# A change to a kernel

A Trainium2 kernel in raw Bass. Each change is traced through the code before it is run; then its result is given, and at the end why.

## The inputs

The reference program's inputs, by name, type and shape:

~~~text
L0_attn_a_x: float32 [1, 2048, 128]
L0_attn_a_W_qkv: float32 [128, 384]
L0_attn_a_q_scale: float32 [128]
L0_attn_a_k_scale: float32 [128]
L0_attn_a_W_out: float32 [128, 128]
L0_attn_b_key_w: float32 [128, 128]
L0_attn_b_key_b: float32 [128]
L0_attn_b_vq_w: float32 [256, 128]
L0_attn_b_out_w: float32 [128, 128]
L0_attn_b_out_b: float32 [128]
L0_ffn_W_r: float32 [128, 128]
L0_ffn_W_k: float32 [128, 128]
L0_ffn_W_v: float32 [128, 128]
L0_ffn_mu_r: float32 [128]
L0_ffn_mu_k: float32 [128]
L1_attn_a_Wq: float32 [128, 128]
L1_attn_a_Wk: float32 [128, 128]
L1_attn_a_Wv: float32 [128, 128]
L1_attn_a_Wo: float32 [128, 128]
L1_attn_a_gn_w: float32 [128]
L1_attn_a_gn_b: float32 [128]
L1_attn_b_Wq: float32 [128, 128]
L1_attn_b_Wk: float32 [128, 128]
L1_attn_b_Wv: float32 [128, 128]
L1_attn_b_Wo: float32 [128, 128]
L1_attn_b_gamma: float32 [128]
L1_attn_b_beta: float32 [128]
L1_attn_b_Wg1: float32 [128, 8]
L1_attn_b_Wg2: float32 [8, 128]
L1_ffn_gate_w: float32 [128, 8]
L1_ffn_w1: float32 [8, 128, 512]
L1_ffn_w2: float32 [8, 512, 128]
L1_ffn_w3: float32 [8, 128, 512]
~~~

## The kernel

This version passes the check below. Parts that the changes do not touch are left out, as marked.

~~~python
import concourse.bass as bass
from concourse import mybir
from contextlib import ExitStack
FP32 = mybir.dt.float32
BF16 = mybir.dt.bfloat16
U32 = mybir.dt.uint32
ACT = mybir.ActivationFunctionType
ALU = mybir.AluOpType
AX = mybir.AxisListType
T = 2048
D = 128
H = 16
HD = D // H
P = 128
NT = T // P
# ... lines 16 to 18 left out
E = 8
F = 512
NF = F // P
TOP = 2
ST = TOP * NT + E - 1
# ... lines 24 to 31 left out
C_IDENT = 0
# ... lines 33 to 37 left out
C_QMASK = C_RANK + E
# ... lines 39 to 42 left out
WEIGHTS = [("qkv", 3 * D), ("wout", D), ("wr", D), ("wk", D), ("wv", D), ("hk", D), ("hv", D), ("hq", D), ("ho", D),
           ("rq", D), ("rk", D), ("rv", D), ("ro", D), ("lq", D), ("lk", D), ("lv", D), ("lo", D), ("lg1", HD),
           ("gate", E)]
VECTORS = ["q_scale", "k_scale", "key_b", "mu_r", "mu_k", "gn_w", "gn_b", "gamma", "beta"]
LOADS = 1 + len(WEIGHTS) + len(VECTORS)
def build(nc, io):
    ctx = ExitStack()
    with ctx:
        def sb(name, shape, dt=FP32):
            return ctx.enter_context(nc.sbuf_tensor(name, shape, dt))
        stage_sems = []
        def sem(name):
            stage_sems.append(nc.alloc_semaphore(name=name))
            return stage_sems[-1]
# ... lines 57 to 75 left out
        w1 = sb("w1", [P, E, F])
        w3 = sb("w3", [P, E, F])
        w2 = sb("w2", [P, E, NF, D])
# ... lines 79 to 81 left out
        arena = sb("arena", [P, 24 * 1024 + 8])
        ps = ctx.enter_context(nc.psum_tensor("ps", [P, 8, CH], FP32))
        ident = cst[:, C_IDENT:C_IDENT + P]
        pick = cst[:, C_PICK:C_PICK + HD * P].rearrange("p (e m) -> p e m", e=HD)
        head_mean = cst[:, C_HEAD:C_HEAD + P]
        rank = cst[:, C_RANK:C_RANK + E]
# ... lines 88 to 92 left out
        slots = [nc.dram_tensor(f"slots{i}", [ST * P, ROW], FP32, kind="Internal").ap() for i in range(2)]
        results = [nc.dram_tensor(f"results{i}", [(TOP * NT + ST) * P, D], FP32, kind="Internal").ap() for i in range(2)]
        slots_cleared = ctx.enter_context(nc.semaphore("slots_cleared"))
        EMPTY1 = E * F // ROW
        empty = [(0, EMPTY1, w2[:].rearrange("p e f d -> p (e f d)")[:, 0:EMPTY1 * ROW].rearrange("p (s c) -> p s c", c=ROW)),
                 (EMPTY1, ST, arena[:, 11 * NT * D:11 * NT * D + (ST - EMPTY1) * ROW].rearrange("p (s c) -> p s c", c=ROW))]
        loaded = ctx.enter_context(nc.semaphore("loaded"))
        moe_loaded = ctx.enter_context(nc.semaphore("moe_loaded"))
# ... lines 101 to 107 left out
        class Norm:
# ... lines 109 to 116 left out
            def vector(self, dve, after=lambda g: None):
# ... lines 118 to 125 left out
                nc.vector.tensor_tensor(sq, diff, diff, ALU.mult)
                nc.vector.tensor_scalar(mean, mean, 0.5, None, ALU.mult)
                link(nc.vector.tensor_scalar(m2, m2, 1.0 / D, self.eps, ALU.mult, ALU.add))
                nc.vector.scalar_tensor_tensor(out=var, in0=sq, scalar=0.25, in1=m2, op0=ALU.mult,
                                               op1=ALU.add).then_inc(self.var_ready, 1)
                for g in range(n // 4):
                    dve.wait_ge(self.rstd_ready, g + 1)
                    for t in range(4 * g, 4 * g + 4):
                        ins = nc.vector.tensor_scalar(self.dst[:, t, :], self.src[:, t, :], small[:, 0, t:t + 1],
                                                      small[:, 5, t:t + 1], ALU.subtract, ALU.mult)
# ... lines 136 to 142 left out
            def tensor(self, pe, groups=None):
                for g in groups or range(self.n // 4):
# ... lines 145 to 147 left out
                    for i in range(4):
                        ins = nc.tensor.transpose(ps[:, self.banks[g % 2], i * P:(i + 1) * P],
                                                  self.dst[:, 4 * g + i, :], ident)
                    ins.then_inc(self.turned, 1)
            def scalar(self, act, groups=None):
                for g in groups or range(self.n // 4):
                    act.wait_ge(self.turned, g + 1)
                    nc.scalar.copy(xT[:, g * CH:(g + 1) * CH], ps[:, self.banks[g % 2], :]).then_inc(self.out, 1)
# ... lines 156 to 216 left out
        def softmax_attention():
# ... lines 218 to 229 left out
            with ExitStack() as mem:
                def own(name, shape, dt=FP32):
                    return mem.enter_context(nc.sbuf_tensor(name, shape, dt))
                spare = w1[:].rearrange("p e f -> p (e f)")
# ... lines 234 to 236 left out
                vg = w3[:].rearrange("p e f -> p (e f)").rearrange("p (b t j m) -> p b t j m", b=2, t=NT, j=GH)
# ... lines 238 to 251 left out
                with nc.Block() as block:
                    @block.vector
                    def _(dve):
                        norm.vector(dve)
                        dve.wait_ge(tables_loaded, 32)
                        nc.vector.tensor_copy(identb, ident)
                        nc.vector.tensor_copy(cstb[:, P:3 * P], cst[:, C_QMASK:C_QMASK + 2 * P])
                        dve.wait_ge(empty_zeroed, len(empty))
                        for a, b, dst in empty:
                            nc.vector.tensor_scalar(dst[:, :, D].bitcast(U32), count[:, TOP * NT + a:TOP * NT + b], float(P), row_number,
                                                    ALU.mult, ALU.add).then_inc(empty_ready, 1)
# ... lines 263 to 269 left out
                        nc.vector.tensor_scalar(qscaled[:], col["q_scale"], float(HD) ** -0.5, None, ALU.mult).then_inc(scaled, 1)
# ... lines 271 to 301 left out
                    def _(act):
                        norm.scalar(act)
                        for t in range(NT):
                            act.wait_ge(projected, t + 1)
                            nc.scalar.copy(qk.rearrange("p (s t) d -> p s t d", s=2)[:, :, t, :],
# ... lines 307 to 327 left out
                with nc.Block() as block:
# ... lines 329 to 361 left out
                    def _(act):
                        act.wait_ge(scaled, 1)
                        def take_mid(g):
                            s, o = g // NC, slice(g % NC * CH, (g % NC + 1) * CH)
                            act.wait_ge(rest_ready, g + 1)
                            nc.scalar.copy(parts[:, s, 1, o], rest[:, s, o]).then_inc(mid, 1)
                        for g in range(2 * NC):
# ... lines 369 to 373 left out
                            nc.scalar.copy(parts[:, s, 0, o], feat[:, s, o]).then_inc(high, 1)
# ... lines 375 to 424 left out
                ST, S, O = 0, 4, 7
                DEPTH = 3
                with nc.Fori(0, 2) as i:
                    with nc.Block() as block:
# ... lines 429 to 456 left out
                        def keep_values(dve, k):
# ... lines 458 to 463 left out
                            for t in range(TPC):
                                ins = nc.vector.tensor_tensor(
                                    ctxt[:, c * TPC + t, bass.ds(i * (2 * GH * HD) + b * GH * HD, GH * HD)].rearrange("p (j d) -> p j d", j=GH),
                                    o[:, t, :, 0:HD],
                                    rec[:, k % 2, t].rearrange("p (j a) -> p j a", a=1).to_broadcast([P, GH, HD]), ALU.mult)
# ... lines 469 to 505 left out
                        def _(pe):
# ... lines 507 to 527 left out
                            def scores(u, j):
# ... lines 529 to 535 left out
                                ins = nc.tensor.matmul(ps[:, ST + j, off:CH], Ks[b][:, j, kt * P:(kt + 1) * P],
                                                       Qs[b][:, j, c * CH + off:(c + 1) * CH], start=True, stop=not diagonal)
                                if diagonal:
                                    ins = nc.tensor.matmul(ps[:, ST + j, off:off + P], identb, kmask, start=False, stop=True)
# ... lines 540 to 551 left out
                            for what, n, *j in PLAN:
# ... lines 553 to 563 left out
                                if what == "turn values":
                                    pe.wait_ge(o_out, n + 1)
                                    m = free_bank(what, n)
                                    for t in range(TPC):
                                        ins = nc.tensor.transpose(ps[:, S + m % DEPTH, t * P:(t + 1) * P],
                                                                  osb[:, n % 2, t * P:(t + 1) * P], ident)
                                    ins.then_inc(ring_ready, 1)
                        @block.scalar
                        def _(act):
                            for what, n, *j in PLAN:
                                if what == "scores":
# ... lines 575 to 578 left out
                                    nc.scalar.activation(probs[:, n % 2, j[0], off:CH], ps[:, ST + j[0], off:CH],
                                                         ACT.Exp).then_inc(exp_done, 1)
                                if what == "values":
                                    k = UNIT[n][0]
                                    if n + 1 == u0[k + 1]:
# ... lines 584 to 586 left out
                                        nc.scalar.copy(osb[:, k % 2, :], ps[:, O, :]).then_inc(o_out, 1)
# ... lines 588 to 593 left out
        def project_out(name, src, weight, source_norm):
            turned = sem(name + "_turned")
            copied = sem(name + "_copied")
            product = sem(name + "_product")
            added = sem(name + "_added")
            with nc.Block() as block:
                @block.sync
                def _(sp):
                    sp.dma_start(w1[:], io["w1"].rearrange("e h f -> h e f")).then_inc(moe_loaded, 16)
                    sp.dma_start(w3[:], io["w3"].rearrange("e h f -> h e f")).then_inc(moe_loaded, 16)
                    sp.dma_start(w2[:], io["w2"].rearrange("e (t f) h -> f e t h", f=P)).then_inc(moe_loaded, 16)
                @block.tensor
                def _(pe):
                    def turn(g):
                        if g >= 2:
                            pe.wait_ge(copied, g - 1)
                        for t in range(TPC):
                            ins = nc.tensor.transpose(ps[:, g % 2, t * P:(t + 1) * P], src[:, g * TPC + t, :], ident)
# ... lines 612 to 614 left out
                    for g in range(NC):
                        pe.wait_ge(copied, g + 1)
# ... lines 617 to 625 left out
                def _(act):
                    for g in range(NC):
                        act.wait_ge(turned, g + 1)
                        nc.scalar.copy(xT[:, g * CH:(g + 1) * CH], ps[:, g % 2, :]).then_inc(copied, 1)
# ... lines 630 to 637 left out
        def channel_mix(name):
# ... lines 639 to 656 left out
            with nc.Block() as block:
                @block.vector
                def _(dve):
                    norm.vector(dve)
                    for c in range(NC):
                        o = slice(c * CH, (c + 1) * CH)
                        dve.wait_ge(differed, c + 1)
                        nc.vector.scalar_tensor_tensor(out=xk[:, o], in0=diff[:, o], scalar=col["mu_k"], in1=xt[:, o],
                                                       op0=ALU.mult, op1=ALU.add)
                        nc.vector.scalar_tensor_tensor(out=xr[:, o], in0=diff[:, o], scalar=col["mu_r"], in1=xt[:, o],
                                                       op0=ALU.mult, op1=ALU.add).then_inc(mixed_r, 1)
                    for c in range(NC):
# ... lines 669 to 672 left out
                        nc.vector.tensor_tensor(rv[:, o], ps[:, 6 + c % 2, :], r[:, o], ALU.mult).then_inc(gated, 1)
# ... lines 674 to 721 left out
        def linear_attention(name, kind):
            wq, wk, wv = {"gated": ("hq", "hk", "hv"), "retention": ("rq", "rk", "rv"), "lightning": ("lq", "lk", "lv")}[kind]
            at = [0]
            def take(words):
                at[0] += words
                return arena[:, at[0] - words:at[0]]
            q = take(2 * CH).rearrange("p (b t) -> p b t", b=2)
            k = take(2 * CH).rearrange("p (b t) -> p b t", b=2)
            dec = take(2 * CH).rearrange("p (b t) -> p b t", b=2)
            vs = take(2 * CH).rearrange("p (b t) -> p b t", b=2)
            upd = take(2 * CH).rearrange("p (b t) -> p b t", b=2)
            SB, ZB = HD + 4, HD
            LAG = 4
            state = take(SB * CH).rearrange("p (b t) -> p b t", b=SB)
            z = take(ZB * CH).rearrange("p (b t) -> p b t", b=ZB)
            vrep = take(HD * P).rearrange("p (e h d) -> p e h d", e=HD, h=H)
            orep = take(HD * P).rearrange("p (e m) -> p e m", e=HD)
            y = take(T)
            gate = take(T)
            g1 = take(2 * CH)[0:HD, :].rearrange("p (b t) -> p b t", b=2)
            negb = take(1)
            VB = 4
            vd = take(VB * CH).rearrange("p (b t) -> p b t", b=VB)
# ... lines 745 to 774 left out
            with nc.Block() as block:
                @block.gpsimd
                def _(pool):
                    norm.gpsimd(pool)
                    wvT = w[wv][:].rearrange("p (h e) -> p h e", e=HD)
                    if kind == "gated":
                        nc.gpsimd.tensor_scalar(negb, col["key_b"], -1.0, None, ALU.mult).then_inc(negb_ready, 1)
                    for e in range(HD):
                        nc.gpsimd.tensor_copy(vrep[:, e], wvT[:, :, e:e + 1].to_broadcast([P, H, HD])).then_inc(rep_ready, 1)
                    for n in range(NC * HD):
# ... lines 785 to 789 left out
                        nc.gpsimd.tensor_tensor(z[:, n % ZB, :], state[:, n % SB, :], q[:, c % 2, :], ALU.mult).then_inc(z_ready, 1)
# ... lines 791 to 805 left out
                def _(dve):
                    norm.vector(dve)
                    def update(n):
# ... lines 809 to 823 left out
                        nc.vector.tensor_tensor(upd[:, n % 2, :], v_in, k[:, n // HD % 2, :], ALU.mult).then_inc(upd_ready, 1)
                    update(0)
                    for n in range(NC * HD):
# ... lines 827 to 836 left out
                        nc.vector.tensor_tensor_scan(
                            out=state[:, n % SB, :], data0=a, data1=upd[:, n % 2, :],
                            initial=0.0 if c == 0 else state[:, (n - HD) % SB, CH - 1:CH],
                            op0=ALU.mult, op1=ALU.add).then_inc(scanned, 1)
# ... lines 841 to 849 left out
                def copy_out(act, c):
                    act.wait_ge(z_used, (c + 1) * HD)
                    nc.scalar.copy(y[:, c * CH:(c + 1) * CH], ps[:, 6 + c % 2, :]).then_inc(sum_out, 1)
                @block.scalar
                def _(act):
                    def take_kq(c):
# ... lines 856 to 864 left out
                        elif kind == "retention":
                            nc.scalar.copy(k[:, c % 2, :], pk).then_inc(kq_out, 1)
                        else:
                            nc.scalar.activation(k[:, c % 2, :], pk, ACT.Silu).then_inc(kq_out, 1)
                        act.wait_ge(kq_ready, 2 * c + 2)
                        pq = ps[:, 3, :]
                        if kind == "gated":
                            nc.scalar.copy(q[:, c % 2, :], pq).then_inc(kq_out, 1)
                        elif kind == "retention":
                            nc.scalar.mul(q[:, c % 2, :], pq, float(HD) ** -0.5).then_inc(kq_out, 1)
                        else:
                            nc.scalar.activation(q[:, c % 2, :], pq, ACT.Silu).then_inc(kq_out, 1)
# ... lines 877 to 879 left out
                    for n in range(NC * HD):
                        c, e = n // HD, n % HD
                        if kind == "lightning" and n in by_pe:
# ... lines 883 to 886 left out
                            nc.scalar.activation(vs[:, m % 2, :], ps[:, 4 + m % 2, :], ACT.Silu).then_inc(v_out, 1)
                        if e == 1 and c + 1 < NC:
# ... lines 889 to 891 left out
                            nc.scalar.activation(v_full[:, c % 2, :], ps[:, 0, :],
                                                 ACT.Silu if kind == "lightning" else ACT.Copy).then_inc(v_full_out, 1)
                        if e == 2 and kind == "lightning":
                            act.wait_ge(g_ready, c + 1)
                            nc.scalar.copy(g1[:, c % 2, :], ps[0:HD, 1, :]).then_inc(g_out, 1)
                        if e == 3 and kind == "lightning":
                            act.wait_ge(gate_ready, c + 1)
                            nc.scalar.copy(gate[:, c * CH:(c + 1) * CH], ps[:, 1, :]).then_inc(gate_out, 1)
# ... lines 900 to 984 left out
        def retention_out(name, y, z):
# ... lines 986 to 999 left out
            with nc.Block() as block:
                @block.vector
                def _(dve):
# ... lines 1003 to 1007 left out
                    link(nc.vector.tensor_tensor(dev[:, 1:2], dev[:, 0:1], dev[:, 0:1], ALU.mult))
# ... lines 1009 to 1012 left out
                    link(nc.vector.tensor_tensor(sc[:, 3:4], sc[:, 2:3], col["gn_w"], ALU.mult))
                    for c in range(NC):
                        o = slice(c * CH, (c + 1) * CH)
                        nc.vector.tensor_scalar(yn[:, o], y[:, o], sc[:, 0:1], sc[:, 3:4], ALU.subtract, ALU.mult).then_inc(scaled, 1)
# ... lines 1017 to 1046 left out
        def lightning_out(name, y, gate):
# ... lines 1048 to 1051 left out
            added = sem(name + "_added")
            with nc.Block() as block:
                @block.vector
                def _(dve):
                    norm.vector(dve)
                    for c in range(NC):
                        o = slice(c * CH, (c + 1) * CH)
                        dve.wait_ge(norm.turned, c + 1)
                        nc.vector.tensor_scalar(xT[:, o], ps[:, c % 2, :], col["gamma"], col["beta"], ALU.mult, ALU.add).then_inc(norm.out, 1)
                    for c in range(NC):
                        x_statistics(dve, added, c - 1)
                        dve.wait_ge(product, c + 1)
                        xs = x[:, c * TPC:(c + 1) * TPC, :].rearrange("p t d -> p (t d)")
                        nc.vector.tensor_tensor(xs, ps[:, 2 + c % 2, :], xs, ALU.add).then_inc(added, 1)
                    x_statistics(dve, added, NC - 1)
                @block.scalar
                def _(act):
                    for c in range(NC):
                        o = slice(c * CH, (c + 1) * CH)
                        nc.scalar.activation(gate[:, o], gate[:, o], ACT.Sigmoid).then_inc(gate_ready, 1)
                @block.gpsimd
                def _(pool):
                    norm.gpsimd(pool)
                    for c in range(NC):
                        o = slice(c * CH, (c + 1) * CH)
                        pool.wait_ge(norm.out, c + 1)
                        pool.wait_ge(gate_ready, c + 1)
                        nc.gpsimd.tensor_tensor(xT[:, o], xT[:, o], gate[:, o], ALU.mult).then_inc(gated, 1)
                @block.tensor
                def _(pe):
                    norm.tensor(pe)
                    for c in range(NC):
                        pe.wait_ge(gated, c + 1)
                        if c >= 2:
                            pe.wait_ge(added, c - 1)
                        for t in range(TPC):
                            ins = nc.tensor.matmul(ps[:, 2 + c % 2, t * P:(t + 1) * P],
                                                   xT[:, c * CH + t * P:c * CH + (t + 1) * P], w["lo"][:], start=True, stop=True)
                        ins.then_inc(product, 1)
        def experts(name, slot_rows, result_rows, last):
            at = [0]
            def take(words):
                at[0] += words
                return arena[:, at[0] - words:at[0]]
            lg, l2, eq, oh1, oh2, ex, msk, t0, place = (take(NT * E).rearrange("p (t e) -> p t e", e=E) for _ in range(9))
            both = take(NT * E).rearrange("p (t e) -> p t e", e=E)
            m1, m2, mx, s1, s2 = (take(NT).rearrange("p (t a) -> p t a", a=1) for _ in range(5))
            carry, tot, upto = (take(NT * E).rearrange("p (e t) -> p e t", e=E) for _ in range(3))
            over = take(E * NT).rearrange("p (e t) -> p e t", e=E)
            tiles, tiles_upto, first_slot, ones8 = (take(E) for _ in range(4))
            before = take(P)
            ones = take(P)
            passed = take(ST * E).rearrange("p (s e) -> p s e", e=E)
            expert_f = take(ST)
            expert_of = take(ST).bitcast(U32)
            spot = take(TOP * NT).rearrange("p (k t) -> p k t", k=TOP)
            slot_of = take(TOP * NT).bitcast(U32).rearrange("p (k t) -> p k t", k=TOP)
            sent = take(TOP * NT * ROW).rearrange("p (k t c) -> p k t c", k=TOP, t=NT)
# ... lines 1110 to 1117 stand in the diff
            takes = back.rearrange("p b t s -> p (b t s)").rearrange("p (b t s) -> p b t s", b=2, t=NT)
            near, apart, seat = take(NT), take(NT), take(NT)
            norm = Norm(name, x, sent[:, 0, :, 0:D], NT, 1e-5)
# ... lines 1121 to 1129 stand in the diff
            y_back = [sem(f"{name}_y_back{g}") for g in range(NC)]
            x_stored = sem(name + "_x_stored")
            gate32 = take(P // NC)
            logitsT = take(CH)
            weights_ready, second_weighted = sem(name + "_weights_ready"), sem(name + "_second_weighted")
            gate_ready, logits_out = sem(name + "_gate_ready"), sem(name + "_logits_out")
            x_added = sem(name + "_x_added")
            with nc.Block() as block:
                @block.vector
                def _(dve):
                    nc.vector.memset(ones, 1.0)
                    nc.vector.memset(ones8, 1.0)
                    nc.vector.tensor_scalar(before, cst[:, C_QMASK:C_QMASK + P], 0.0, None, ALU.is_lt)
                    nc.vector.tensor_scalar(sent[:, :, :, D].bitcast(U32), count[:, 0:TOP * NT].rearrange("p (k t) -> p k t", k=TOP),
                                            float(P), row_number, ALU.mult, ALU.add)
                    nc.vector.tensor_scalar(carry, count[:, 0:NT].rearrange("p (a t) -> p a t", a=1).to_broadcast([P, E, NT]),
                                            0.0, None, ALU.is_gt)
                    norm.vector(dve)
                    link = Chain(dve, link_sem)
                    def wide(a):
                        return a.to_broadcast([P, NT, E])
                    def per_expert(a):
                        return a.rearrange("p (a e) -> p a e", a=1).to_broadcast([P, NT, E])
                    def first_max(src, m, onehot):
                        link(nc.vector.tensor_reduce(out=m[:, :, 0], in_=src, axis=AX.X, op=ALU.max))
                        link(nc.vector.tensor_tensor(eq, src, wide(m), ALU.is_equal))
                        link(nc.vector.tensor_tensor(eq, eq, per_expert(rank), ALU.mult))
                        link(nc.vector.tensor_reduce(out=mx[:, :, 0], in_=eq, axis=AX.X, op=ALU.max))
                        link(nc.vector.tensor_tensor(onehot, eq, wide(mx), ALU.is_equal))
                    def multiplier(k, src, m, s):
                        link(nc.vector.scalar_tensor_tensor(out=msk, in0=lg, scalar=-1.0, in1=lg, op0=ALU.mult, op1=ALU.max))
                        link(nc.vector.tensor_tensor(msk, msk, wide(m), ALU.max))
                        link(nc.vector.tensor_tensor(t0, wide(m), lg, ALU.subtract))
                        link(nc.vector.scalar_tensor_tensor(out=msk, in0=msk, scalar=0.02, in1=t0, op0=ALU.mult, op1=ALU.is_ge))
                        nc.vector.tensor_tensor(t0, src, wide(m), ALU.subtract).then_inc(exp_in, 1)
                        dve.wait_ge(exp_out, k)
                        link(nc.vector.tensor_tensor(ex, ex, msk, ALU.mult))
                        link(nc.vector.tensor_reduce(out=s[:, :, 0], in_=ex, axis=AX.X, op=ALU.add))
                        nc.vector.reciprocal(s, s).then_inc(weights_ready, 1)
                        dve.wait_ge(weights_ready, k)
                    dve.wait_ge(logits, 1)
                    nc.vector.tensor_copy(logitsT, ps[:, 2, :]).then_inc(logits_out, 1)
                    dve.wait_ge(logits, 2)
                    link(nc.vector.tensor_copy(lg.rearrange("p (c t) e -> p c t e", c=NC),
                                               ps[:, 3, :].rearrange("p (t c m) -> p c t m", t=TPC, c=NC)[:, :, :, 0:E]))
                    first_max(lg, m1, oh1)
                    link(nc.vector.scalar_tensor_tensor(out=l2, in0=oh1, scalar=NEG, in1=lg, op0=ALU.mult, op1=ALU.add))
                    first_max(l2, m2, oh2)
                    nc.vector.tensor_tensor(both, oh1, oh2, ALU.add).then_inc(chosen, 1)
                    dve.wait_ge(counted, 1)
                    link(nc.vector.tensor_copy(tot, ps[:, 3, NT * E:2 * NT * E].rearrange("p (t e) -> p e t", e=E)))
                    link(nc.vector.tensor_tensor_scan(upto.rearrange("p e t -> p (e t)"), carry.rearrange("p e t -> p (e t)"),
                                                      tot.rearrange("p e t -> p (e t)"), 0.0, ALU.mult, ALU.add))
                    link(nc.vector.scalar_tensor_tensor(
                        out=over, in0=count[:, 0:NT].rearrange("p (a t) -> p a t", a=1).to_broadcast([P, E, NT]), scalar=float(P),
                        in1=upto[:, :, NT - 1:NT].to_broadcast([P, E, NT]), op0=ALU.mult, op1=ALU.is_lt))
                    link(nc.vector.tensor_reduce(out=tiles, in_=over, axis=AX.X, op=ALU.add))
                    link(nc.vector.tensor_tensor_scan(tiles_upto, ones8, tiles, 0.0, ALU.mult, ALU.add))
                    link(nc.vector.tensor_tensor(first_slot, tiles_upto, tiles, ALU.subtract))
                    link(nc.vector.tensor_tensor(place, upto.rearrange("p e t -> p t e"), tot.rearrange("p e t -> p t e"), ALU.subtract))
                    link(nc.vector.scalar_tensor_tensor(out=place, in0=per_expert(first_slot), scalar=float(P), in1=place,
                                                        op0=ALU.mult, op1=ALU.add))
                    link(nc.vector.tensor_tensor(place, place, ps[:, 3, 0:NT * E].rearrange("p (t e) -> p t e", e=E), ALU.add))
                    link(nc.vector.tensor_tensor(t0, oh1, place, ALU.mult))
                    link(nc.vector.tensor_reduce(out=spot[:, 0, :], in_=t0, axis=AX.X, op=ALU.add))
                    link(nc.vector.tensor_tensor(t0, oh2, place, ALU.mult))
                    link(nc.vector.tensor_reduce(out=spot[:, 1, :], in_=t0, axis=AX.X, op=ALU.add))
                    nc.vector.tensor_copy(slot_of, spot).then_inc(slots_known, 1)
                    nc.vector.tensor_tensor(apart, spot[:, 0, :], spot[:, 1, :], ALU.subtract).then_inc(seat_link, 1)
                    def find_takers(s):
                        dve.wait_ge(seat_link, 3 * s + 1)
                        if s >= 1:
                            dve.wait_ge(takes_ready, 2 * s)
                        nc.vector.scalar_tensor_tensor(out=near, in0=spot[:, 0, :], scalar=float(s * P), in1=apart, op0=ALU.is_ge,
                                                       op1=ALU.mult).then_inc(seat_link, 1)
                        dve.wait_ge(seat_link, 3 * s + 2)
                        nc.vector.scalar_tensor_tensor(out=near, in0=spot[:, 0, :], scalar=float((s + 1) * P), in1=near, op0=ALU.is_lt,
                                                       op1=ALU.mult).then_inc(seat_link, 1)
                        dve.wait_ge(seat_link, 3 * s + 3)
                        nc.vector.scalar_tensor_tensor(out=seat, in0=spot[:, 1, :], scalar=-float(s * P), in1=near, op0=ALU.add,
                                                       op1=ALU.add).then_inc(seat_link, 1)
                        dve.wait_ge(seat_link, 3 * s + 4)
                        if s >= 2:
                            dve.wait_ge(x_turned, s - 1)
                        for half in (0, 1):
                            t = slice(half * NT // 2, (half + 1) * NT // 2)
                            nc.vector.tensor_tensor(takes[:, s % 2, t], count.rearrange("p (a s) -> p a s", a=1).to_broadcast([P, NT // 2, P]),
                                                    seat[:, t].rearrange("p (t a) -> p t a", a=1).to_broadcast([P, NT // 2, P]),
                                                    ALU.is_equal).then_inc(takes_ready, 1)
                    find_takers(0)
                    link(nc.vector.tensor_tensor(passed, count[:, 0:ST].rearrange("p (s a) -> p s a", a=1).to_broadcast([P, ST, E]),
                                                 tiles_upto.rearrange("p (a e) -> p a e", a=1).to_broadcast([P, ST, E]), ALU.is_ge))
                    link(nc.vector.tensor_reduce(out=expert_f, in_=passed, axis=AX.X, op=ALU.add))
                    nc.vector.tensor_scalar(expert_of, expert_f, float(E - 1), None, ALU.min).then_inc(slots_known, 1)
                    find_takers(1)
                    def take_turned(s):
                        dve.wait_ge(x_turned, s + 1)
# ... lines 1227 to 1244 stand in the diff
                            if s >= YB:
                                dve.wait_ge(y_stored[s % YB], 16 * (s // YB))
                            nc.vector.tensor_copy(y[:, s % YB, :], ps[:, 7, 0:D]).then_inc(y_ready, 1)
                    multiplier(1, lg, m1, s1)
                    multiplier(2, l2, m2, s2)
                    for g in range(NC):
                        dve.wait_ge(y_back[g], 16 * TOP)
                        chunk = slice(g * TPC, (g + 1) * TPC)
                        for t in range(g * TPC, (g + 1) * TPC):
                            ins = nc.vector.scalar_tensor_tensor(out=x[:, t, :], in0=back[:, 0, t, :], scalar=s1[:, t, :],
                                                                 in1=x[:, t, :], op0=ALU.mult, op1=ALU.add)
                        ins.then_inc(x_added, 1)
                        dve.wait_ge(x_added, 2 * g + 1)
                        dve.wait_ge(second_weighted, g + 1)
                        nc.vector.tensor_tensor(x[:, chunk, :], x[:, chunk, :], back[:, 1, chunk, :], ALU.add).then_inc(x_added, 1)
                        dve.wait_ge(x_added, 2 * g + 2)
                        if not last:
                            statistics(range(g * TPC, (g + 1) * TPC), x)
                @block.gpsimd
                def _(pool):
                    norm.gpsimd(pool)
                    nc.gpsimd.memset(gate32, 0.0).then_inc(gate_ready, 1)
                    pool.wait_ge(gate_ready, 1)
                    nc.gpsimd.tensor_copy(gate32[:, 0:E], w["gate"][:]).then_inc(gate_ready, 1)
                    pool.wait_ge(sent_ready, NC)
                    pool.wait_ge(slots_known, 1)
                    for t in range(NT):
                        for k in range(TOP):
                            nc.gpsimd.indirect_dma_start(
                                out=slot_rows, out_offset=bass.IndirectOffsetOnAxis(ap=slot_of[:, k, t:t + 1], axis=0),
                                in_=sent[:, k, t, :], in_offset=None).then_inc(dispatched, 16)
                    for s in range(ST):
                        for i, (a, b) in enumerate(LOADS_OF_SLOTS):
                            if s == a:
                                pool.wait_ge(slots_loaded[i], 16)
                        pool.wait_ge(y_ready, s + 1)
                        nc.gpsimd.indirect_dma_start(
                            out=result_rows, out_offset=bass.IndirectOffsetOnAxis(ap=xs[:, s, D:ROW].bitcast(U32), axis=0),
                            in_=y[:, s % YB, :], in_offset=None).then_inc(y_stored[s % YB], 16)
                @block.sync
                def _(sp):
                    sp.wait_ge(dispatched, 16 * TOP * NT)
                    for i, done in enumerate(slots_loaded):
                        a, b = LOADS_OF_SLOTS[i]
                        sp.dma_start(xs[:, a:b, :], slot_rows[a * P:b * P, :].rearrange("(s p) c -> p s c", p=P)).then_inc(done, 16)
                    for b in range(YB):
                        sp.wait_ge(y_stored[b], 16 * len(range(b, ST, YB)))
                    for g in range(NC):
                        for k in range(TOP):
                            r = k * T + g * CH
                            sp.dma_start(back[:, k, g * TPC:(g + 1) * TPC, :],
                                         result_rows[r:r + CH, :].rearrange("(t p) d -> p t d", p=P)).then_inc(y_back[g], 16)
                    if last:
                        for g in range(NC):
                            sp.wait_ge(x_added, 2 * (g + 1))
                            t = slice(g * TPC, (g + 1) * TPC)
                            sp.dma_start(io["out"].rearrange("a (t p) d -> p (a t) d", p=P)[:, t, :], x[:, t, :]).then_inc(x_stored, 16)
                        sp.wait_ge(x_stored, 16 * NC)
                @block.scalar
                def _(act):
                    norm.scalar(act)
# ... lines 1306 to 1323 stand in the diff
                    act.wait_ge(weights_ready, 2)
                    for g in range(NC):
                        act.wait_ge(y_back[g], 16 * TOP)
                        for t in range(g * TPC, (g + 1) * TPC):
                            ins = nc.scalar.mul(back[:, 1, t, :], back[:, 1, t, :], s2[:, t, :])
                        ins.then_inc(second_weighted, 1)
                @block.tensor
                def _(pe):
                    norm.tensor(pe)
                    pe.wait_ge(gate_ready, 2)
                    for c in range(NC):
                        pe.wait_ge(norm.out, c + 1)
                        ins = nc.tensor.matmul(ps[c * 32:c * 32 + 32, 2, :], gate32, xT[:, c * CH:(c + 1) * CH], start=True, stop=True)
                    ins.then_inc(logits, 1)
                    pe.wait_ge(logits_out, 1)
                    for t in range(TPC):
                        ins = nc.tensor.transpose(ps[:, 3, t * P:(t + 1) * P], logitsT[:, t * P:(t + 1) * P], ident)
                    ins.then_inc(logits, 1)
                    pe.wait_ge(chosen, 1)
                    sel = both.rearrange("p t e -> p (t e)")
                    nc.tensor.matmul(ps[:, 3, 0:NT * E], before, sel, start=True, stop=True)
                    nc.tensor.matmul(ps[:, 3, NT * E:2 * NT * E], ones, sel, start=True, stop=True).then_inc(counted, 1)
                    pe.wait_ge(moe_loaded, 48)
                    pe.wait_ge(slots_known, 2)
                    expert = {}
                    def turn_x(s):
                        if s >= 1:
                            pe.wait_ge(xsT_ready, s)
                        if s < EARLY:
                            for t in range(NT):
                                if t % (NT // 2) == 0:
                                    pe.wait_ge(takes_ready, 2 * s + 1 + t // (NT // 2))
                                ins = nc.tensor.matmul(ps[:, 6, 0:P], sent[:, 0, t, 0:D], takes[:, s % 2, t, :],
                                                       start=t == 0, stop=t == NT - 1)
                            ins.then_inc(x_turned, 1)
                            return
                        for i, (a, b) in enumerate(LOADS_OF_SLOTS):
                            if s == a:
                                pe.wait_ge(slots_loaded[i], 16)
                        nc.tensor.transpose(ps[:, 6, 0:P], xs[:, s, 0:D], ident).then_inc(x_turned, 1)
                    turn_x(0)
                    for i in range(ST + 2):
# ... lines 1366 to 1384 stand in the diff
                        if s >= 0:
                            pe.wait_ge(hidT_ready, s + 1)
# ... lines 1387 to 1393 stand in the diff
        channel_mix("f0")
        linear_attention("g", "gated")
        channel_mix("f1")
        end_stage()
        linear_attention("r", "retention")
        experts("m0", slots[0], results[0], last=False)
        linear_attention("l", "lightning")
        end_stage()
        experts("m1", slots[1], results[1], last=True)
def constants():
    import numpy as np
    c = np.zeros((P, C_F32), np.float32)
    c[:, C_IDENT:C_IDENT + P] = np.eye(P)
    ch = np.arange(P)
    for e in range(HD):
        c[ch, C_PICK + e * P + ch // HD * HD + e] = 1.0
    c[:, C_HEAD:C_HEAD + P] = (ch[:, None] // HD == ch[None, :] // HD) / HD
    h = ch // HD
    c[:, C_RET] = 1.0 - 2.0 ** (-5.0 - h * (8.0 / H))
    start = 2.0 ** (-2.0 ** (-(np.log2(H) - 3)))
    slope = np.array([start * start ** i for i in range(H)], np.float32) * np.float32(1.0 + 1e-05)
    c[:, C_LT] = np.exp(-slope.astype(np.float64))[h]
    c[:, C_RANK:C_RANK + E] = E - np.arange(E)
    c[:, C_QMASK:C_QMASK + P] = np.where(ch[None, :] > ch[:, None], NEG, 0.0)
    c[:, C_KMASK:C_KMASK + P] = np.where(ch[:, None] > ch[None, :], NEG, 0.0)
    c[:, C_COUNT:C_PART] = np.arange(C_PART - C_COUNT)
    c[:, C_PART] = ch
    return c
def kernel(**inputs):
    import numpy as np
    import concourse.bacc as bacc
    from concourse.bass_utils import run_bass_kernel_spmd
    a = {k: np.asarray(v) for k, v in inputs.items()}
    vq = a["L0_attn_b_vq_w"]
    given = {
        "x": a["L0_attn_a_x"], "cst": constants(),
        "qkv": a["L0_attn_a_W_qkv"], "wout": a["L0_attn_a_W_out"],
        "wr": a["L0_ffn_W_r"].T, "wk": a["L0_ffn_W_k"].T, "wv": a["L0_ffn_W_v"].T,
        "hk": a["L0_attn_b_key_w"].T, "hv": vq[:D].T, "hq": vq[D:].T, "ho": a["L0_attn_b_out_w"].T,
        "rq": a["L1_attn_a_Wq"].T, "rk": a["L1_attn_a_Wk"].T, "rv": a["L1_attn_a_Wv"].T, "ro": a["L1_attn_a_Wo"].T,
        "lq": a["L1_attn_b_Wq"], "lk": a["L1_attn_b_Wk"], "lv": a["L1_attn_b_Wv"], "lo": a["L1_attn_b_Wo"],
        "lg1": a["L1_attn_b_Wg1"], "lg2": a["L1_attn_b_Wg2"], "gate": a["L1_ffn_gate_w"],
        "out_b": a["L0_attn_b_out_b"], "w1": a["L1_ffn_w1"], "w2": a["L1_ffn_w2"], "w3": a["L1_ffn_w3"],
        "q_scale": a["L0_attn_a_q_scale"], "k_scale": a["L0_attn_a_k_scale"], "key_b": a["L0_attn_b_key_b"],
        "mu_r": a["L0_ffn_mu_r"], "mu_k": a["L0_ffn_mu_k"], "gn_w": a["L1_attn_a_gn_w"], "gn_b": a["L1_attn_a_gn_b"],
        "gamma": a["L1_attn_b_gamma"], "beta": a["L1_attn_b_beta"],
    }
    nc = bacc.Bacc("TRN2", target_bir_lowering=False, num_devices=1)
    arrays, io = {}, {}
    for name, v in given.items():
        v = np.ascontiguousarray(v)
        arrays["in_" + name] = v
        io[name] = nc.dram_tensor("in_" + name, v.shape, mybir.dt.from_np(v.dtype), kind="ExternalInput").ap()
    io["out"] = nc.dram_tensor("out_x", (1, T, D), FP32, kind="ExternalOutput").ap()
    build(nc, io)
    r = run_bass_kernel_spmd(nc, [arrays], core_ids=[0])
    return r.results[0]["out_x"]
~~~

## The check

Each version is built for the chip and then run in the instruction-level simulator with its race detector on. The run must end, and the outputs must be finite and agree with the reference within bounds. A version can fail by a data race, a semaphore race, a deadlock, NaN or inf, wrong values, a read of memory that it has not written, or a refusal by the build. The simulator fills memory that was never written with NaN and refuses most reads of bytes that still belong to an earlier tile.

## Change 1, to the kernel above

~~~diff
--- before.py
+++ after.py
@@ -1110,8 +1110,9 @@
             xs = take(ST * ROW).rearrange("p (s c) -> p s c", c=ROW)
             xsT = take(2 * P).rearrange("p (b t) -> p b t", b=2)
             act_a = take(2 * F).rearrange("p (b f) -> p b f", b=2)
-            hid = take(2 * F).rearrange("p (b f) -> p b f", b=2)
-            hidT = take(2 * F).rearrange("p (b f t) -> p b f t", b=2, f=NF)
+            UB = 3
+            hidT = take(UB * F).rearrange("p (b f t) -> p b f t", b=UB, f=NF)
+            w_up = take(UB * 2 * F).rearrange("p (b k f t) -> p b k f t", b=UB, k=2, f=NF)
             YB = EARLY + 2
             y = take(YB * D).rearrange("p (b d) -> p b d", b=YB)
             back = take(TOP * NT * D).rearrange("p (k t d) -> p k t d", k=TOP, t=NT)
@@ -1121,9 +1122,9 @@
             LOADS_OF_SLOTS = [(EARLY, 7), (7, 11), (0, EARLY), (11, 15), (15, 27), (27, ST)]
             logits, link_sem, exp_in, exp_out, chosen, counted, sent_ready, slots_known = (sem(f"{name}_{n}") for n in (
                 "logits", "link", "exp_in", "exp_out", "chosen", "counted", "sent_ready", "slots_known"))
-            dispatched, x_turned, xsT_ready, up_ready, silu_out, hid_ready, hid_turned, hidT_ready, down_ready, y_ready = (
-                sem(f"{name}_{n}") for n in ("dispatched", "x_turned", "xsT_ready", "up_ready", "silu_out", "hid_ready",
-                                             "hid_turned", "hidT_ready", "down_ready", "y_ready"))
+            dispatched, x_turned, xsT_ready, up_ready, silu_out, hidT_ready, w1_copied, w3_copied, down_ready, y_ready = (
+                sem(f"{name}_{n}") for n in ("dispatched", "x_turned", "xsT_ready", "up_ready", "silu_out", "hidT_ready",
+                                             "w1_copied", "w3_copied", "down_ready", "y_ready"))
             slots_loaded = [sem(f"{name}_slots_loaded{i}") for i in range(len(LOADS_OF_SLOTS))]
             seat_link, takes_ready = sem(name + "_seat_link"), sem(name + "_takes_ready")
             y_stored = [sem(f"{name}_y_stored{i}") for i in range(YB)]
@@ -1227,18 +1228,29 @@
                         if s >= 2:
                             dve.wait_ge(up_ready, s - 1)
                         nc.vector.tensor_copy(xsT[:, s % 2, :], ps[:, 6, 0:P]).then_inc(xsT_ready, 1)
+                    def copy_w3(s):
+                        if s >= UB:
+                            dve.wait_ge(up_ready, s - UB + 1)
+                        e = nc.vector.value_load(expert_of[0:1, s:s + 1], min_val=0, max_val=E - 1)
+                        nc.vector.tensor_copy(w_up[:, s % UB, 1].rearrange("p f t -> p (f t)"), w3[:, e, :]).then_inc(w3_copied, 1)
+                    dve.wait_ge(moe_loaded, 48)
+                    dve.wait_ge(slots_known, 2)
+                    copy_w3(0)
                     take_turned(0)
+                    copy_w3(1)
                     for i in range(ST + 2):
+                        if i + 2 < ST:
+                            copy_w3(i + 2)
                         if i + 2 < EARLY:
                             find_takers(i + 2)
                         if i + 1 < ST:
                             take_turned(i + 1)
                         if i < ST:
                             dve.wait_ge(silu_out, i + 1)
-                            if i >= 2:
-                                dve.wait_ge(hid_turned, i - 1)
-                            nc.vector.tensor_tensor(hid[:, i % 2, :], ps[:, 2 + i % 2, :], act_a[:, i % 2, :],
-                                                    ALU.mult).then_inc(hid_ready, 1)
+                            if i >= UB:
+                                dve.wait_ge(down_ready, i - UB + 1)
+                            nc.vector.tensor_tensor(hidT[:, i % UB].rearrange("p f t -> p (f t)"), ps[:, UB + i % UB, :], act_a[:, i % 2, :],
+                                                    ALU.mult).then_inc(hidT_ready, 1)
                         s = i - 2
                         if s >= 0:
                             dve.wait_ge(down_ready, s + 1)
@@ -1306,18 +1318,22 @@
                     for g in range(NC):
                         t = slice(g * TPC, (g + 1) * TPC)
                         nc.scalar.copy(sent[:, 1, t, 0:D], sent[:, 0, t, 0:D]).then_inc(sent_ready, 1)
-                    for i in range(ST + 1):
-                        if i < ST:
-                            act.wait_ge(up_ready, i + 1)
-                            if i >= 2:
-                                act.wait_ge(hid_ready, i - 1)
-                            nc.scalar.activation(act_a[:, i % 2, :], ps[:, i % 2, :], ACT.Silu).then_inc(silu_out, 1)
-                        s = i - 1
-                        if s >= 0:
-                            act.wait_ge(hid_turned, s + 1)
-                            if s >= 2:
-                                act.wait_ge(down_ready, s - 1)
-                            nc.scalar.copy(hidT[:, s % 2, :, :].rearrange("p f t -> p (f t)"), ps[:, 4 + s % 2, :]).then_inc(hidT_ready, 1)
+                    def copy_w1(s):
+                        if s >= UB:
+                            act.wait_ge(up_ready, s - UB + 1)
+                        e = nc.scalar.value_load(expert_of[0:1, s:s + 1], min_val=0, max_val=E - 1)
+                        nc.scalar.copy(w_up[:, s % UB, 0].rearrange("p f t -> p (f t)"), w1[:, e, :]).then_inc(w1_copied, 1)
+                    act.wait_ge(moe_loaded, 48)
+                    act.wait_ge(slots_known, 2)
+                    copy_w1(0)
+                    copy_w1(1)
+                    for i in range(ST):
+                        if i + 2 < ST:
+                            copy_w1(i + 2)
+                        act.wait_ge(up_ready, i + 1)
+                        if i >= 2:
+                            act.wait_ge(hidT_ready, i - 1)
+                        nc.scalar.activation(act_a[:, i % 2, :], ps[:, i % UB, :], ACT.Silu).then_inc(silu_out, 1)
                     for k in (1, 2):
                         act.wait_ge(exp_in, k)
                         nc.scalar.activation(ex, t0, ACT.Exp).then_inc(exp_out, 1)
@@ -1366,19 +1382,14 @@
                         if i < ST:
                             expert[i] = nc.tensor.value_load(expert_of[0:1, i:i + 1], min_val=0, max_val=E - 1)
                             pe.wait_ge(xsT_ready, i + 1)
-                            if i >= 2:
-                                pe.wait_ge(hid_ready, i - 1)
-                            nc.tensor.matmul(ps[:, i % 2, :], xsT[:, i % 2, :], w1[:, expert[i], :], start=True, stop=True)
-                            nc.tensor.matmul(ps[:, 2 + i % 2, :], xsT[:, i % 2, :], w3[:, expert[i], :],
-                                             start=True, stop=True).then_inc(up_ready, 1)
-                        s = i - 1
-                        if 0 <= s < ST:
-                            pe.wait_ge(hid_ready, s + 1)
-                            if s >= 2:
-                                pe.wait_ge(hidT_ready, s - 1)
-                            for f in range(NF):
-                                ins = nc.tensor.transpose(ps[:, 4 + s % 2, f * P:(f + 1) * P], hid[:, s % 2, f * P:(f + 1) * P], ident)
-                            ins.then_inc(hid_turned, 1)
+                            if i >= UB:
+                                pe.wait_ge(hidT_ready, i - UB + 1)
+                            for k, copied in ((0, w1_copied), (1, w3_copied)):
+                                pe.wait_ge(copied, i + 1)
+                                for f in range(NF):
+                                    ins = nc.tensor.matmul(ps[:, k * UB + i % UB, f * P:(f + 1) * P], w_up[:, i % UB, k, f, :],
+                                                           xsT[:, i % 2, :], start=True, stop=True)
+                            ins.then_inc(up_ready, 1)
                         if i + 1 < ST:
                             turn_x(i + 1)
                         s = i - 2
@@ -1387,7 +1398,7 @@
                             if s >= 1:
                                 pe.wait_ge(y_ready, s)
                             for f in range(NF):
-                                ins = nc.tensor.matmul(ps[:, 7, 0:D], hidT[:, s % 2, f, :], w2[:, expert[s], f, :],
+                                ins = nc.tensor.matmul(ps[:, 7, 0:D], hidT[:, s % UB, f, :], w2[:, expert[s], f, :],
                                                        start=f == 0, stop=f == NF - 1)
                             ins.then_inc(down_ready, 1)
         softmax_attention()
~~~

### Trace

1. The hunks, in order.
 - Arena: `hid` goes, `hidT` grows from 2 to `UB = 3` slots, and `w_up` of 3 × 2 × 512 words is new.
 - Semaphores: `hid_ready` and `hid_turned` go, `w1_copied` and `w3_copied` come.
 - Vector: `copy_w3`, waits on `moe_loaded` and `slots_known`, and a product written straight into `hidT` from banks 3 to 5.
 - Scalar: `copy_w1`, Silu from banks 0 to 2, and the transposed-hidden copies removed.
 - Tensor: eight 128-column up matmuls per slot from `w_up`, with the transposes removed.
 - Tensor down product: `hidT[:, s % UB]`.

2. Arena space. The words through `slot_of` are 1152 + 128 + 80 + 384 + 128 + 32 + 256 + 312 + 39 + 39 + 32 + 32 = 2614. `ROW` is left out; with one index word after D it is 129, which `xs[:, s, D:ROW]` as a one-column offset supports.
 Then `sent` 4128 gives 6742, `xs` 5031 gives 11773, `xsT` 12029, `act_a` 13053, `hidT` 14589 and `w_up` 17661. `EARLY` is below 7, so `y` is at most 8 × 128 = 1024, giving 18685. `back` gives 22781, the three seats 22829, `gate32` 22861 and `logitsT` 23373.
 The arena holds 24584 words, so it fits, and the tensor itself does not grow.

3. Does the shift make the tail meet another user? The `empty` source lies at word 22528, for 8 × 129 = 1032 words, and is copied out early. The old tail stopped before it; the new one can reach it.
 Linear attention already spans that area: 5 × 1024 + 6144 + 4096 + 2048 + 4096 + 1024 = 22528, so `negb` is word 22528 itself. Stage "g" writes it with `nc.gpsimd.tensor_scalar(negb, ...)`, long before experts "m0". A clearing DMA still reading there would race with that write in the passing version. The clearing wait itself is left out. The printed order therefore puts the source's last read before stage "g", and experts come later still. No new conflict shows.

4. Layout of the new product. Formerly the result was tokens by F, then transposed. Now `w_up[:, i % UB, k, f, :]` is stationary, [D, 128 hidden], and `xsT[:, i % 2, :]` is moving, [D, 128 tokens]. The Trainium skill gives `lhsT.T @ rhs`, so the output is hidden by tokens at columns f*P to (f+1)*P. This is the layout the down product wants: `hidT[:, s % UB, f, :]` is [hidden in chunk f, tokens].
 The copy of `w3[:, e, :]` into the flattened "p (f t)" keeps column f*128 + t, matching `w2`'s "e (t f) h" blocks of P. Values agree.

5. Four `start=True` matmuls in one bank: does a later one damage an earlier one? The Trainium skill's PSUM page says `first_mm` clears only the written bits of the bank, not the data. No matmul here accumulates onto another (`start=True, stop=True`). All four regions survive, and 512 columns fill one bank exactly.

6. Banks. Slot i uses i % 3 and 3 + i % 3, so 0 to 5; bank 6 is `turn_x` and bank 7 is down. The old readers of 4 and 5 are gone.
 First trip: bank 3 held the counts, read by Vector in the `place` chain before `slots_known`. PE has `pe.wait_ge(slots_known, 2)` first. Bank 2 is first rewritten at i = 2, after `logits_out`.
 Reuse at i = 3: PE waits `hidT_ready` ≥ 1, so Vector's read of bank 3 for slot 0 is done. That product itself waited `silu_out` ≥ 1, so Scalar's read of bank 0 is done. At i = 38 the wait is 36, covering slot 35, the same slot modulo 3. Adjacent slots are always in different ones of banks 0 to 5, so two engines at work on adjacent slots do not share one of these.

7. `w_up` reuse. `copy_w1(3)` waits `up_ready` ≥ 1 before writing slot 0, which up(0) read; `copy_w1(38)` waits 36, meaning ups 0 to 35. The increment sits on the last of eight matmuls, and the Trainium skill states that matmuls complete in program order. `copy_w3` has the same wait on the other half k = 1. PE reads each half after `w1_copied` or `w3_copied` ≥ i + 1, and each of those has one incrementing engine. Every word is written before its read.

8. `act_a` and `hidT`. Scalar waits `hidT_ready` ≥ i - 1 for i ≥ 2, so product i - 2 has finished reading that half. Vector at i = 3 waits `down_ready` ≥ 1 before rewriting `hidT` slot 0, and at i = 38 waits 36. PE down(s) waits `hidT_ready` ≥ s + 1. The wait counts match the slot counts.
 `xsT` keeps `up_ready` ≥ s - 1, so ups 0 to s - 2 are done with that half.

9. New operands. `expert_of` is written by Vector with the second `slots_known` increment; Scalar and Vector both wait for 2 before `value_load`, so the load is not of stale bytes. `w1` and `w3` are covered by `moe_loaded` ≥ 48, three DMAs of 16 each. The copies are SBUF to SBUF with register offsets bounded to 0..7. The product takes one PSUM input and one SBUF input, within VectorE's limit. `value_load` on those two engines has no printed earlier use; the Trainium skill does not say otherwise, which leaves a small build risk.

10. Does the tighter coupling deadlock? Start: Vector makes w3 copy 0 and Scalar w1 copies 0 and 1. `turn_x(0)` needs `takes_ready` 2, given by `find_takers(0)` earlier. `take_turned(0)` gives `xsT_ready` 1, and up(0) runs.
 Trip i = 0: Vector's `copy_w3(2)` has no `up_ready` wait. `take_turned(1)` needs `turn_x(1)`, which follows up(0). Silu 0 then gives product 0.
 Trip i = 10: `copy_w3(12)` needs `up_ready` 10, so up(9). That needs `xsT_ready` 10, made in trip 8, `w3_copied` 10 from trip 7, and `hidT_ready` 7. `take_turned(11)` needs `x_turned` 12, after up(10), which needs `w1_copied` 11, made by Scalar in trip 8. PE's preceding down(7) needs `hidT_ready` 8 and `y_ready` 7, both made by trip 9. Then Silu 10 follows `up_ready` 11, and Vector's `down_ready` 9 is down(8), which needs `hidT_ready` 9 and `y_ready` 8. All are earlier.

11. Tail: `copy_w3` stops at i = 36. At i = 39 and 40 PE only does down(37) and down(38), and Vector copies y out. Scalar's loop ends after Silu 38 and goes to `exp_in`, which Vector raises afterwards; no removed copy is owed there. The removed `hid_ready` and `hid_turned` have no remaining waiter in the printed lines.

12. Weighing. The riskiest new access is the overwrite of `w_up` by two engines, closed by `wait_ge(up_ready, s - UB + 1)` with the increment on the last matmul. Next is the shifted arena tail, closed by stage "g" already writing there. No fault was met, so the forecast is a pass, with slight doubt over `value_load` on the two engines and over unseen lines.

Verdict before the run: it passes the check (chance of passing: 88 in 100).

### Result

The version passed the check. It also gave the right result on a Trainium2 chip.

## Why change 1 passed

A near version failed with a data race:

~~~text
RaceCondition: Single-core race (core 0)
WRITE(arena) without proper synchronization with prior op READ(arena) which is PE instruction #3160, but this WRITE is only synchronized with PE instructions through #3159.
Prior Instruction I-9577 :  PE Matmult out=[dt.float32@ps_set+3584:[[4096, 128], [1, 128]]] in=[dt.float32@w2_set:R[PE_tmp_9575][[4096, 128], [1, 128]], dt.float32@arena_set+13053:[[24584, 128], [1, 128]]] start_tensor_calc=True stop_tensor_calc=False tile_size=(128, 128) tile_position=(0, 0) 
[cut]
~~~

From that version to this one:

~~~diff
--- before.py
+++ after.py
@@ -1399,5 +1399,5 @@
                                 pe.wait_ge(y_ready, s)
                             for f in range(NF):
-                                ins = nc.tensor.matmul(ps[:, 7, 0:D], hidT[:, s % 2, f, :], w2[:, expert[s], f, :],
+                                ins = nc.tensor.matmul(ps[:, 7, 0:D], hidT[:, s % UB, f, :], w2[:, expert[s], f, :],
                                                        start=f == 0, stop=f == NF - 1)
                             ins.then_inc(down_ready, 1)
~~~

The risky place is `hidT`, which now has three slots. Vector writes slot `i % UB` after `dve.wait_ge(down_ready, i - UB + 1)`, so product i waits only for down product i - 3 and those before it. That is enough only if down product s reads slot `s % UB`, as the line `hidT[:, s % UB, f, :]` does. Product 6 rewrites slot 0 after down(3), the latest reader of that slot.

The near version read `hidT[:, s % 2, f, :]`. The address in the message, `arena_set+13053`, is where `hidT` begins: slot 0, f = 0. There down(4) also reads slot 0, while product 6 waits for only four down products. The PE order is up(6), `turn_x(7)`, down(4). Vector's `take_turned(7)` reaches only the `turn_x(7)`, which fits "through #3159" with the read at #3160. The message names the read but not the writing instruction, so the pair down(4) and product 6 is likely.

Even without a race the near version would read wrong slots: down(2) would take slot 0, and its wait on `y_ready` 2 puts it after product 3 has refilled that slot. The message shows no values from that version.

The rule comes from the code: reader and writer must use one slot count, and the reuse wait must be at least as strict as that count needs. The message shows the breach.

The trace in hindsight. The forecast was right. Step 8 decided it, with "at i = 38 waits 36" and the same wait at i = 3; the slot in the down product's read is quoted only in steps 1 and 4 and never set against the wait, so that pairing was left short, and step 12 ranked `w_up` first without naming `hidT`. The start of `hidT` in step 2, 13053, matches the message. Steps 2 and 3 rest on left-out values of `ROW`, `EARLY` and the clearing wait. The result settles the `value_load` doubt of step 9: the build accepts it on both engines, and the chip run gave the right result.

To carry over. When a buffer's slot count changes, check that every write index, every read index and the reuse wait all use the new count, and walk the first trips where the old and new moduli disagree.
